# A change to a kernel

A Trainium2 kernel in raw Bass. Each change is traced through the code before it is run; then its result is given, and at the end why.

## The inputs

From the reference program:

~~~python
kernel_name = 'mk_hybrid_d2_jaxref_r8_174a96'
~~~

The reference program's inputs, by name, type and shape:

~~~text
L0_attn_a_x: float32 [2, 1024, 128]
L0_attn_a_Wq: float32 [1024, 128]
L0_attn_a_Wk: float32 [256, 128]
L0_attn_a_Wv: float32 [256, 128]
L0_attn_a_Wo: float32 [128, 1024]
L0_attn_a_qA: float32 [8, 128]
L0_attn_a_qB: float32 [1024, 8]
L0_attn_a_kA: float32 [8, 128]
L0_attn_a_kB: float32 [256, 8]
L0_attn_a_vA: float32 [8, 128]
L0_attn_a_vB: float32 [256, 8]
L0_attn_a_oA: float32 [8, 1024]
L0_attn_a_oB: float32 [128, 8]
L0_attn_b_Wq: float32 [128, 128]
L0_attn_b_bq: float32 [128]
L0_attn_b_Wk: float32 [128, 128]
L0_attn_b_bk: float32 [128]
L0_attn_b_Wv: float32 [128, 128]
L0_attn_b_bv: float32 [128]
L0_attn_b_Wo: float32 [128, 128]
L0_attn_b_bo: float32 [128]
L0_ffn_gate_query: float32 [16, 128]
L0_ffn_log_temp: float32 []
L0_ffn_w1: float32 [16, 128, 512]
L0_ffn_b1: float32 [16, 512]
L0_ffn_w2: float32 [16, 512, 128]
L0_ffn_b2: float32 [16, 128]
L1_attn_a_Wq: float32 [128, 128]
L1_attn_a_Wk: float32 [128, 128]
L1_attn_a_Wv: float32 [128, 128]
L1_attn_a_Wo: float32 [128, 128]
L1_attn_b_time_decay: float32 [128]
L1_attn_b_time_first: float32 [128]
L1_attn_b_time_mix_k: float32 [1, 1, 128]
L1_attn_b_time_mix_v: float32 [1, 1, 128]
L1_attn_b_time_mix_r: float32 [1, 1, 128]
L1_attn_b_W_key: float32 [128, 128]
L1_attn_b_W_value: float32 [128, 128]
L1_attn_b_W_receptance: float32 [128, 128]
L1_attn_b_W_output: float32 [128, 128]
L1_ffn_ln1_w: float32 [128]
L1_ffn_c_attn_w: float32 [128, 384]
L1_ffn_c_proj_w: float32 [128, 128]
L1_ffn_ln2_w: float32 [128]
L1_ffn_router_w: float32 [128, 8]
L1_ffn_w1: float32 [128, 2048]
L1_ffn_w2: float32 [2048, 128]
~~~

## The kernel

This version passes the check below. Parts that the changes do not touch are left out, as marked.

~~~python
from contextlib import ExitStack, contextmanager
import concourse.bass as bass
from concourse import mybir
import numpy as np
F32 = mybir.dt.float32
U32 = mybir.dt.uint32
BF16 = mybir.dt.bfloat16
F32R = mybir.dt.float32r
ALU = mybir.AluOpType
ACT = mybir.ActivationFunctionType
AX = mybir.AxisListType.X
P = 128
B, T = 2, 1024
NT = T // P
TT = B * NT
N = B * T
HALF = 512
MASKED = -1.0e30
NQ, NKV, HD, RANK = 16, 4, 64, 8
REP = NQ // NKV
LORA_SCALE = 16 / RANK
NH, HD8 = 16, 8
# ... lines 23 to 27 left out
class Stage:
    def __init__(self, nc, ctx):
        self.nc, self.ctx = nc, ctx
        self.pool = [ctx.enter_context(nc.semaphore(f"stage_sem{n}")) for n in range(26)]
        self.names = {}
    def sb(self, name, shape, dt=F32):
        self.names[name] = self.names.get(name, 0) + 1
        if self.names[name] > 1:
            name = f"{name}_{self.names[name]}"
        return self.ctx.enter_context(self.nc.sbuf_tensor(name, shape, dt))
@contextmanager
def phase(S, n_sems):
    sems = S.pool[:n_sems]
    with S.nc.Block() as block:
        yield block, sems
    nums = [s.num for s in sems]
    S.nc.multi_engine_barrier(list(S.nc.engines), sems_to_clear=range(min(nums), max(nums) + 1))
class Chain:
    def __init__(self, eng, sem):
        self.eng, self.sem, self.n = eng, sem, 0
# ... lines 48 to 53 left out
    def link(self, ins):
        self.mark(ins)
        self.wait()
def load(S, pairs):
    with phase(S, 1) as (block, (landed,)):
        @block.sync
        def _(sp):
            for dst, src in pairs:
                sp.dma_start(dst, src).then_inc(landed, 16)
            sp.wait_ge(landed, 16 * len(pairs))
def layer_norm(S, src, wcol=None):
# ... lines 65 to 90 left out
        def _(act):
            act.wait_ge(var_ready, 1)
            act.activation(S.rstd[:], S.rstd[:], ACT.Sqrt).then_inc(std_ready, 1)
            for g in range(TT // 4):
                act.wait_ge(tp_ready, g + 1)
                act.activation(S.XTf[:, g * HALF:(g + 1) * HALF], S.PS[:, g % 2, :], ACT.Copy,
                               scale=1.0 if wcol is None else wcol).then_inc(tp_read, 1)
class Unit:
    def __init__(self, chains, dst, bias=None, add_scale=None, rows=P, func=None, scale=None,
                 row_bias=None):
        self.chains, self.dst, self.bias, self.add_scale, self.rows = chains, dst, bias, add_scale, rows
        self.func, self.scale, self.row_bias = func, scale, row_bias
def products(S, units):
    on_dve = [u.add_scale is not None or u.row_bias is not None or (n % 2 == 0 and u.func is None) for n, u in enumerate(units)]
    before = [sum(on_dve[:n + 1]) for n in range(len(units))]
    def used(u):
        return max(sl.stop for sl, _ in u.chains)
# ... lines 108 to 148 left out
def channel_units(S, w, dst, src=None, bias=None, func=None, scale=None):
# ... lines 150 to 152 left out
def token_units(S, w, dst, src=None, add_scale=None, bias=None):
    src = S.XTf if src is None else src
    units = []
# ... lines 156 to 160 left out
def units_of(nk):
    out = []
    for side in range(2):
        js = range(4 * side, 4 * side + 4)
        for kt in range(nk(js[-1])):
            out.append((side, kt, P * next(n for n, j in enumerate(js) if nk(j) > kt)))
    return out
# ... lines 168 to 171 left out
def schedule(nh, nk, lead, group, row_sums, after):
    units, groups = units_of(nk), row_groups(nk)
    L = max(len(units), 5)
    behind = (2 * L + 4 if len(groups) < NT else L + L // 2 + 1) if lead else 0
    at = [[] for _ in range(nh * L + behind + 12)]
# ... lines 177 to 187 left out
        for u, (side, kt, c0) in enumerate(units):
# ... lines 189 to 197 left out
def attention(S, F, nh, nk, tri, use_max):
    units, groups = units_of(nk), row_groups(nk)
    nu, nr, lead, PS = len(units), len(groups), use_max, S.PS
    at = schedule(nh, nk, lead, F.group, F.row_sums, F.after)
    BUFS, BUFP = 4, S.Pt.shape[1]
    with phase(S, 26) as (block, sems):
        (v_step, rows_ready, max_done, split_done, c_split, c_turned, c_copied, cols_ready, exp_done, hi_act, hi_dve,
         lo_pool, lo_dve, pv_done, div_step, divided, row_summed, spread_done) = sems[:18]
        loaded, c_loaded = sems[18:22], sems[22:26]
# ... lines 207 to 233 left out
        def c_psum(h):
            return rows_bank(("turn", h, 0), 64)[0:F.parts_rows, :].bitcast(BF16)
# ... lines 236 to 261 left out
        def _(pool):
            def values(h):
                if h < F.n_values:
                    if h >= F.v_bufs:
                        pool.wait_ge(pv_done, (h - F.v_bufs + 1) * nu)
                    F.prepare_v(pool, h, v_step)
            values(0)
            values(1)
            for events in at:
                for what, h, i in events:
                    U = h * nu + i
# ... lines 273 to 277 left out
        def _(pe):
# ... lines 279 to 292 left out
            for events in at:
                for what, h, i in events:
# ... lines 295 to 314 left out
                    elif what == "cols":
                        side, kt, c0 = units[i]
                        U = h * nu + i
# ... lines 318 to 329 left out
                        bank = PS[:, banks[U % len(banks)], :]
                        ins = F.cols_mm(pe, h, kt, bank[:, c0:HALF], side * HALF + c0, (side + 1) * HALF, hid is None)
                        if hid is not None:
                            ins = pe.matmul(bank[:, hid[0]], S.ident_b[:], hid[1], start=False, stop=True,
                                            skip_group_check=True)
# ... lines 335 to 338 left out
                    elif what == "values_hi":
                        side, kt, c0 = units[i]
                        U = h * nu + i
# ... lines 342 to 346 left out
                        if whole(U):
                            pe.wait_ge(exp_done, U + 1)
                            pe.matmul(out, F.v_tile(h, kt).bitcast(F32), S.Pt[:, U % BUFP, c0:HALF], start=start,
                                      stop=(h + 1) % F.group == 0 and kt == nk(4 * side + 3) - 1,
                                      skip_group_check=True).then_inc(pv_done, 1)
                        else:
                            hi_made(pe, U)
                            pe.matmul(out, F.v_tile(h, kt), S.Ph[:, U % BUFP, c0:HALF], start=start, stop=False,
                                      skip_group_check=True)
                    elif what == "values_lo" and not whole(h * nu + i):
                        side, kt, c0 = units[i]
                        U = h * nu + i
                        lo_made(pe, U)
                        pe.matmul(PS[0:F.m, 6 + side, c0:HALF], F.v_tile(h, kt), S.Pl[:, U % BUFP, c0:HALF],
                                  start=False, stop=(h + 1) % F.group == 0 and kt == nk(4 * side + 3) - 1,
                                  skip_group_check=True).then_inc(pv_done, 1)
        @block.vector
        def _(dve):
            own = Chain(dve, split_done)
# ... lines 366 to 373 left out
            for events in at:
                for what, h, i in events:
# ... lines 376 to 395 left out
                    elif what == "split":
                        U, c0 = h * nu + i, units[i][2]
                        if maker(U, F.hi_every, "act") == "dve":
                            dve.wait_ge(exp_done, U + 1)
                            if U >= BUFP:
                                dve.wait_ge(pv_done, U - BUFP + 1)
                            dve.tensor_copy(S.Ph[:, U % BUFP, c0:HALF], S.Pt[:, U % BUFP, c0:HALF]).then_inc(hi_dve, 1)
                        if maker(U, F.lo_every, "pool") == "dve":
                            lo_part(dve, U, c0, lo_dve)
                    elif what == "divide":
                        dve.wait_ge(pv_done, h * nu + last_unit(units, i) + 1)
# ... lines 407 to 412 left out
        def _(act):
            for events in at:
                for what, h, i in events:
                    if what == "cols":
                        side, kt, c0 = units[i]
                        U = h * nu + i
                        act.wait_ge(cols_ready, U + 1)
                        if U >= BUFP:
                            act.wait_ge(pv_done, U - BUFP + 1)
                        b, bank = U % BUFP, PS[:, banks[U % len(banks)], c0:HALF]
                        if maker(U, F.hi_every, "act") == "act":
                            act.activation(S.Ph[:, b, c0:HALF], bank, ACT.Exp).then_inc(hi_act, 1)
                        act.activation(S.Pt[:, b, c0:HALF], bank, ACT.Exp).then_inc(exp_done, 1)
                    elif what == "row_sum":
                        j = groups[i][0]
                        act.wait_ge(max_done, h * nr + i + 1)
                        if i == 0 and h >= 2:
                            act.wait_ge(c_turned, h - 1)
                        if h or i:
# ... lines 432 to 516 stand in the diff
                    xb = chunks[n][0]
# ... lines 518 to 541 stand in the diff
    group, n_load, n_values, v_bufs, v_steps, m = 1, 0, 1, 1, 2, P
    row_sums, parts_rows, n_c = True, 6 * NT, 2
    whole_every, hi_every, lo_every = 0, 4, 3
    after = 3, 4, 1
    def __init__(self, S, Kh, Kl, V, OT):
        self.S, self.Kh, self.Kl, self.V, self.OT = S, Kh, Kl, V, OT
    def rows_mm(self, pe, h, j, out, c0, c1, stop):
        q = self.S.Qw[:, h, j * P:(j + 1) * P]
        b = h // REP
        pe.matmul(out, q, self.Kh[:, b, c0:c1], start=True, stop=False, skip_group_check=True)
        return pe.matmul(out, q, self.Kl[:, b, c0:c1], start=False, stop=stop, skip_group_check=True)
    def cols_mm(self, pe, h, kt, out, q0, q1, stop):
        q, b = self.S.Qw[:, h, q0:q1], h // REP
        pe.matmul(out, self.Kh[:, b, kt * P:(kt + 1) * P], q, start=True, stop=False, skip_group_check=True)
        pe.matmul(out, self.Kl[:, b, kt * P:(kt + 1) * P], q, start=False, stop=False, skip_group_check=True)
        return pe.matmul(out, self.S.ones_b[:], self.S.crow[:, h % 4, q0:q1], start=False, stop=stop, skip_group_check=True)
    def c_rows(self, h):
        return [self.S.crow[0:3, h % 4, :], self.S.irow[0:3, h % 4, :]]
    def prepare_v(self, pool, h, step):
        hi, lo, v = self.S.Vm[:, :, :, 0:HD], self.S.Vm[:, :, :, HD:P], self.V[:, :, :, 0:HD]
        pool.tensor_copy(hi, v).then_inc(step, 1)
        pool.wait_ge(step, 1)
        pool.tensor_tensor(lo, v, hi.bitcast(F32), ALU.subtract).then_inc(step, 1)
    def v_tile(self, h, kt):
        return self.S.Vm[:, h // REP, kt, :]
    def spread(self, pe, h, side, out):
        return pe.matmul(out, self.S.ones_b[:], self.S.irow[:, h % 4, side * HALF:(side + 1) * HALF], start=True, stop=True)
    def divide(self, dve, h, side, step, divided, inv):
        S, n, ch = self.S, 2 * h + side, slice(HD * (h % 2), HD * (h % 2 + 1))
        bank, o = S.PS[:, 6 + side, :], S.Ou[ch, side, :]
        dve.tensor_copy(o, bank[HD:P, :]).then_inc(step, 1)
        dve.wait_ge(step, 2 * n + 1)
        dve.tensor_tensor(o, bank[0:HD, :], o, ALU.add).then_inc(step, 1)
        dve.wait_ge(step, 2 * n + 2)
        dve.tensor_tensor(self.OT[ch, h // REP, h % REP // 2, side * HALF:(side + 1) * HALF], o, inv[ch, :], ALU.mult).then_inc(divided, 1)
def attention_l0a(S, D):
    with ExitStack() as ctx:
        outer, S.ctx = S.ctx, ctx
        V = S.sb("l0a_v", [P, B, NT, P])
        Kh, Kl = S.sb("l0a_kh", [P, B, T], F32R), S.sb("l0a_kl", [P, B, T], F32R)
        S.Qw = S.sb("l0a_qw", [P, B * REP, T], F32R)
        S.crow, S.irow = S.sb("l0a_crow", [P, 4, T], BF16), S.sb("l0a_irow", [P, 4, T], BF16)
        S.Vm, S.Ou = S.sb("l0a_vm", [P, B, NT, P], F32R), S.sb("l0a_ou", [P, 2, HALF])
        S.idle = S.sb("l0a_idle", [P, T], BF16)
# ... lines 586 to 588 left out
        OT = S.sb("l0a_ot", [P, B, 2, T])
# ... lines 590 to 593 left out
            def _(pool):
                pool.memset(S.crow[:], 0.0)
                pool.memset(S.irow[:], 0.0)
        with S.nc.Fori(0, NKV) as g:
# ... lines 598 to 604 left out
            with ExitStack() as S.ctx:
# ... lines 606 to 608 left out
                for b in range(B):
                    heads = [(slice(HD * (h % 2), HD * (h % 2 + 1)), S.Qw[0:HD, REP * b + h, :], S.Qw[HD:P, REP * b + h, :])
# ... lines 611 to 615 left out
            Vf, units = V.rearrange("p b t c -> p (b t) c"), []
# ... lines 617 to 624 left out
            units = []
# ... lines 626 to 632 left out
        S.ctx = outer
def rope_project(S, x, jobs, cosT, sinT, t_cos, t_sin, t_sum, t_hi):
    units = [(job, n) for job in jobs for n in range(T // HALF)]
    with phase(S, 6) as (block, (bank_ready, bank_read, summed, hi_done, lo_done, copied)):
        @block.tensor
        def _(pe):
            for u, ((b, w, ws, scale, targets), n) in enumerate(units):
                if u >= 2:
                    pe.wait_ge(bank_read, 2 * (u - 1))
                xn = x[:, b, n * HALF:(n + 1) * HALF]
                pe.matmul(S.PS[:, 2 * (u % 2), :], w, xn, start=True, stop=True)
                pe.matmul(S.PS[:, 2 * (u % 2) + 1, :], ws, xn, start=True, stop=True).then_inc(bank_ready, 1)
        @block.vector
        def _(dve):
# ... lines 647 to 653 left out
            for u, ((b, w, ws, scale, targets), n) in enumerate(units):
                t0 = n * HALF
# ... lines 656 to 666 left out
        def _(pool):
            for u, ((b, w, ws, scale, targets), n) in enumerate(units):
                pool.wait_ge(bank_read, 2 * (u + 1))
                if u >= 2:
                    pool.wait_ge(lo_done, u - 1)
                    pool.wait_ge(copied, u - 1)
                pool.tensor_tensor(t_sum[:, u % 2, :], t_cos[:, u % 2, :], t_sin[:, u % 2, :], ALU.add).then_inc(summed, 1)
        @block.scalar
        def _(act):
            for u, ((b, w, ws, scale, targets), n) in enumerate(units):
                act.wait_ge(summed, u + 1)
                act.activation(t_hi[:, u % 2, :], t_sum[:, u % 2, :], ACT.Copy, scale=scale).then_inc(hi_done, 1)
                for ch, hi, lo in targets:
                    ins = act.activation(hi[:, n * HALF:(n + 1) * HALF], t_sum[ch, u % 2, :], ACT.Copy, scale=scale)
                ins.then_inc(copied, 1)
def moe_l0(S, D):
    with ExitStack() as ctx:
        outer, S.ctx = S.ctx, ctx
        tA, dA = S.sb("snk_t", [P, NT, B * E0]), S.sb("snk_d", [P, NT, B * E0])
        R = B * E0
# ... lines 687 to 691 left out
        diag = S.sb("diag_tmp", [P, 2, P])
# ... lines 693 to 705 left out
        PS = S.PS
# ... lines 707 to 841 left out
        with phase(S, 4) as (block, (h_ready, gelu_done, eo_ready, eo_read)):
# ... lines 843 to 876 left out
            def _(pool):
                for s in range(NS - POOL_SLOTS, NS):
                    pool.tensor_scalar(OHT[:, s, :], S.iota[:], idxc[:, s:s + 1], gc[:, s:s + 1],
                                       ALU.is_equal, ALU.mult)
            @block.vector
            def _(dve):
                for q in range(4):
                    for s in range(q * (NS - POOL_SLOTS) // 4, (q + 1) * (NS - POOL_SLOTS) // 4):
                        dve.tensor_scalar(OHT[:, s, :], S.iota[:], idxc[:, s:s + 1], gc[:, s:s + 1],
                                          ALU.is_equal, ALU.mult)
                    dve.wait_ge(eo_ready, 4 * (q + 1))
                    for b in range(B):
                        dve.tensor_tensor(EO[:, b, q, :], PS[:, 2 + 2 * (q % 2) + b, 0:P], b2[:, q, :],
                                          ALU.add).then_inc(eo_read, 1)
        units = []
        for b in range(B):
            for t4 in range(NT // 4):
                chains = [(slice(k * P, (k + 1) * P),
                           [(OHT[:, b * 4 + q, (4 * t4 + k) * P:(4 * t4 + k + 1) * P], EO[:, b, q, :]) for q in range(4)])
                          for k in range(4)]
                t0 = b * NT + 4 * t4
                units.append(Unit(chains, S.X[:, t0:t0 + 4, :].rearrange("p t c -> p (t c)"), add_scale=1.0))
        products(S, units)
        S.ctx = outer
# ... lines 901 to 907 stand in the diff
            norm, half_bo = S.sb("l0b_norm", [P, 4, NT, NH]), S.sb("l0b_half_bo", [P, P])
            products(S, token_units(S, w["q"], QKt[:, 0], bias=bias[:, 0, :]) + token_units(S, w["k"], QKt[:, 1], bias=bias[:, 1, :])
                     + token_units(S, w["v"], V.rearrange("p (t c) -> p t c", c=P), bias=bias[:, 2, :]))
            chunks = [(QKt[:, i, NT * b:NT * (b + 1), :], (Q, K)[i][:, b * T:(b + 1) * T]) for i in range(2) for b in range(B)]
            with phase(S, 9) as (block, (squared, summed, rooted, inverse, done, divided, turned, copied, halved)):
                @block.scalar
                def _(act):
                    for c, (x, out) in enumerate(chunks):
                        act.activation(sq[:, c], x, ACT.Square).then_inc(squared, 1)
                    for c in range(4):
                        act.wait_ge(summed, c + 1)
                        act.activation(norm[:, c], norm[:, c], ACT.Sqrt).then_inc(rooted, 1)
                    for c, (x, out) in enumerate(chunks):
                        act.wait_ge(turned, c + 1)
                        banks = S.PS[:, 2 * (c % 2):2 * (c % 2) + 2, :].rearrange("p a c -> p (a c)")
                        act.activation(out, banks, ACT.Copy).then_inc(copied, 1)
                @block.vector
                def _(dve):
                    ch = Chain(dve, done)
                    def total(c):
                        dve.wait_ge(squared, c + 1)
                        dve.tensor_reduce(norm[:, c], sq[:, c].rearrange("p t (h e) -> p t h e", e=HD8), AX,
                                          ALU.add).then_inc(summed, 1)
                    total(0)
                    for c, (x, out) in enumerate(chunks):
# ... lines 933 to 937 left out
                        heads = x.rearrange("p t (h e) -> p t h e", e=HD8)
                        dve.scalar_tensor_tensor(heads, heads, L0B_SCALE if c < B else 1.0,
                                                 norm[:, c].unsqueeze(3).to_broadcast([P, NT, NH, HD8]), ALU.mult,
                                                 ALU.mult).then_inc(divided, 1)
                @block.tensor
                def _(pe):
                    for c, (x, out) in enumerate(chunks):
                        pe.wait_ge(divided, c + 1)
                        if c >= 2:
                            pe.wait_ge(copied, c - 1)
                        for t in range(NT):
                            m = pe.transpose(S.PS[:, 2 * (c % 2) + t // 4, t % 4 * P:(t % 4 + 1) * P], x[:, t, :], S.ident[:])
                        m.then_inc(turned, 1)
                @block.gpsimd
                def _(pool):
                    pool.tensor_scalar(half_bo[:], bias[:, 3, :], 0.5, None, ALU.mult).then_inc(halved, 1)
# ... lines 954 to 970 stand in the diff
    with ExitStack() as ctx:
        outer, S.ctx = S.ctx, ctx
        Y = S.sb("l1f_y", [P, TT, P])
        with phase(S, 1) as (block, (copied,)):
            @block.vector
            def _(dve):
                dve.tensor_copy(Y[:], S.XN[:]).then_inc(copied, 1)
# ... lines 978 to 988 stand in the diff
        moe_l1(S, D, Y)
        with phase(S, 1) as (block, (added,)):
            @block.vector
            def _(dve):
                dve.tensor_tensor(S.X[:], S.X[:], Y[:], ALU.add).then_inc(added, 1)
        S.ctx = outer
def moe_l1(S, D, Y):
    lo, ex = S.sb("rt_l", [P, TT, E1]), S.sb("rt_e", [P, TT, E1])
    mx, sm = S.sb("rt_m", [P, TT]), S.sb("rt_s", [P, TT])
    t8, i8, if8 = S.sb("rt_t8", [P, TT, 8]), S.sb("rt_i8", [P, TT, 8], U32), S.sb("rt_f8", [P, TT, 8])
    gate, g2 = S.sb("rt_g", [P, TT, E1]), S.sb("rt_g2", [P, TT, E1])
    H = S.sb("l1f_h", [P, 4, N])
    W1, W2 = S.sb("l1f_w1", [P, 2, 2 * F1]), S.sb("l1f_w2", [P, 2, 4, P])
    PS = S.PS
    def load_pair(sp, i, pair, landed):
        sp.dma_start(W1[:, i, :], D["l1f_w1"][pair]).then_inc(landed, 16)
        sp.dma_start(W2[:, i, :, :], D["l1f_w2"][pair].rearrange("(f p) c -> p f c", p=P)).then_inc(landed, 16)
    with phase(S, 5) as (block, (routed, shifted, exped, done, first)):
        @block.sync
        def _(sp):
            load_pair(sp, 0, 0, first)
            sp.wait_ge(first, 32)
        psr = PS[:, 0, 0:TT * E1].rearrange("p (t e) -> p t e", e=E1)
        @block.tensor
        def _(pe):
            for t in range(TT):
                m = pe.matmul(psr[:, t, :], S.XTf[:, t * P:(t + 1) * P], S.w["router"], start=True, stop=True)
            m.then_inc(routed, 1)
        @block.scalar
        def _(act):
            act.wait_ge(shifted, 1)
            act.activation(ex[:], lo[:], ACT.Exp).then_inc(exped, 1)
        @block.vector
        def _(dve):
            ch = Chain(dve, done)
            def wide(x):
# ... lines 1025 to 1050 left out
            def _(sp):
                load_pair(sp, 1, body * 2 + 1, landed)
                sp.wait_ge(y_ready, 8)
                load_pair(sp, 0, body * 2 + 2, following)
                sp.wait_ge(landed, 32)
                sp.wait_ge(following, 32)
# ... lines 1057 to 1079 left out
            def _(act):
                for u in range(32):
                    f, n = divmod(u % 16, 4)
                    act.wait_ge(h_ready, u + 1)
                    if u == 16:
                        act.wait_ge(y_ready, 8)
                    act.activation(H[:, f, n * HALF:(n + 1) * HALF], PS[:, u % 4, :], ACT.Gelu).then_inc(gelu_done, 1)
# ... lines 1087 to 1098 left out
def rwkv(S, D):
    with ExitStack() as ctx:
        outer, S.ctx = S.ctx, ctx
# ... lines 1102 to 1104 left out
        K, V, R = (S.sb(f"rw_{x}", [P, N]) for x in "kvr")
# ... lines 1106 to 1121 left out
            def _(act):
                act.activation(wdec[:], S.tdecay[:], ACT.Exp).then_inc(to_act, 1)
# ... lines 1124 to 1126 left out
            def _(act):
                for i in range(3):
                    act.activation(split_b(mixes[i]), Xs[:, :, 1:T1], ACT.Copy, scale=S.tmix[:, i:i + 1]).then_inc(scaled, 1)
            @block.vector
            def _(dve):
                for i in range(3):
                    dve.wait_ge(scaled, i + 1)
                    out = split_b(mixes[i])
                    dve.scalar_tensor_tensor(out, Xs[:, :, 0:T], om[:, i:i + 1], out, ALU.mult, ALU.add)
        products(S, [unit for name, dst, src in (("k", K, mix), ("v", V, A), ("r", R, Bc))
                     for unit in channel_units(S, S.w["rwkv"][name], dst, src=src, func=ACT.Sigmoid if name == "r" else None)])
# ... lines 1138 to 1191 left out
        S.ctx = outer
SQUARES = ["l0b_q", "l0b_k", "l0b_v", "l0b_o", "l1a_q", "l1a_k", "l1a_v", "l1a_o", "c_proj",
           "rw_k", "rw_v", "rw_r", "rw_o"]
PACKED = [(n, P) for n in SQUARES + ["ident", "hidden", "hidden_t", "group", "ones"]] + [
# ... lines 1196 to 1199 left out
        S = Stage(nc, ctx)
        S.X, S.XN = S.sb("x_res", [P, TT, P]), S.sb("x_norm", [P, TT, P])
        S.XTf = S.sb("x_norm_t", [P, N])
        S.stats, S.mv, S.rstd = S.sb("ln_stats", [P, TT, 6]), S.sb("ln_mv", [P, TT, 2]), S.sb("ln_rstd", [P, TT])
        S.PS = ctx.enter_context(nc.psum_tensor("psum_banks", [P, 8, HALF], F32))
        packed, c0, at = S.sb("packed", [P, sum(w for _, w in PACKED)]), 0, {}
        for name, w in PACKED:
            at[name], c0 = packed[:, c0:c0 + w], c0 + w
        S.ident, S.group, S.ones, S.iota, S.tokid = (at[x] for x in ("ident", "group", "ones", "iota", "tokid"))
        S.ln1, S.ln2, S.tmix, S.tdecay, S.tfirst = (at[x] for x in ("ln1", "ln2", "tmix", "tdecay", "tfirst"))
        S.gq = at["gq"]
        S.rowmask = S.sb("rowmask", [P, 4, 96])
        S.ident_b, S.ones_b, S.tri_q = (S.sb(x, [P, P], BF16) for x in ("ident_b", "ones_b", "tri_q"))
        S.tri_k = S.sb("tri_k", [P, HALF], BF16)
        S.w = {"L0_attn_b": {x: at[f"l0b_{x}"] for x in "qkvo"}, "L1_attn_a": {x: at[f"l1a_{x}"] for x in "qkvo"},
               "c_attn": at["c_attn"], "c_proj": at["c_proj"], "router": at["router"],
               "rwkv": {x: at[f"rw_{x}"] for x in "kvro"}}
        S.b_rows = S.sb("b_rows", [P, 4, P])
        S.ltemp = S.sb("ltemp", [P, 1])
        S.nmax, S.cs, S.ct = S.sb("neg_max", [P, 2, NT]), S.sb("c_split", [P, 2, 6, NT], BF16), S.sb("c_turned", [6 * NT, 2, P], BF16)
        S.rsum = S.sb("row_sums", [P, 2, NT])
        S.q_parts, S.k_parts = (nc.dram_tensor(n, (NH, 3, HD8, B, T), BF16).ap() for n in ("q_parts", "k_parts"))
# ... lines 1222 to 1227 left out
            def _(dve):
                dve.memset(S.ones_b[:], 1.0)
                dve.tensor_copy(S.ident_b[:], S.ident[:])
                dve.tensor_copy(S.tri_q[:], at["hidden"])
                dve.tensor_copy(S.tri_k.rearrange("p (r q) -> p r q", q=P), at["hidden_t"].unsqueeze(1).to_broadcast([P, 4, P]))
# ... lines 1233 to 1238 left out
            def _(sp):
                sp.dma_start(out.rearrange("(t p) c -> p t c", p=P), S.X[:]).then_inc(stored, 16)
                sp.wait_ge(stored, 16)
# ... lines 1242 to 1247 left out
    cols = []
    for g in range(NKV):
        q, k, v = [], [], []
        for pair in range(2):
# ... lines 1252 to 1254 left out
        for order in (half, swap):
# ... lines 1256 to 1290 left out
    inv = (f(1) / np.power(f(10000.0), np.arange(0, HD, 2, dtype=f) / f(HD))).astype(f)
# ... lines 1292 to 1307 left out
~~~

## The check

Each version is built for the chip and then run in the instruction-level simulator with its race detector on. The run must end, and the outputs must be finite and agree with the reference within bounds. A version can fail by a data race, a semaphore race, a deadlock, NaN or inf, wrong values, a read of memory that it has not written, or a refusal by the build. The simulator fills memory that was never written with NaN and refuses most reads of bytes that still belong to an earlier tile.

## Change 1, to the kernel above

~~~diff
--- before.py
+++ after.py
@@ -432,85 +432,288 @@
                             act.wait_ge(row_summed, h * nr + i)
                         act.activation(S.idle[:], rows_bank(("rows", h, i), T), ACT.Exp, bias=S.nmax[:, h % 2, j:j + 1],
                                        accum_out=S.rsum[:, h % 2, j:j + 1]).then_inc(row_summed, 1)
+PBUFS, LAG = 4, 2
+def row_jobs(nk):
+    if nk(NT - 1) == 1:
+        return [("window", (i,), 0) for i in range(4)]
+    wide = [("wide", (i,), j) for j in (7, 6, 5, 4) for i in range(4)]
+    small = [("two", (a, a + 1), j) for j in (3, 2) for a in (0, 2)] + [("four", (0, 1, 2, 3), j) for j in (1, 0)]
+    out = []
+    for n, job in enumerate(wide):
+        out.append(job)
+        if n % 3 == 1 and small:
+            out.append(small.pop(0))
+    return out + small
+def side_jobs(ng, nu, nk, use_max, lead):
+    steps = [[] for _ in range(ng * nu + LAG + 5)]
+    if use_max:
+        per, last = row_jobs(nk), max(1, nu - 3)
+        for g in range(ng):
+            if g < lead:
+                steps[0] += [("rows", g, job) for job in per] + [("turn", g, 0)]
+            else:
+                s0 = 1 + (g - lead) * nu
+                for n, job in enumerate(per):
+                    steps[s0 + n * last // len(per)].append(("rows", g, job))
+                steps[s0 + last].append(("turn", g, 0))
+    units = units_of(nk)
+    for g in range(ng):
+        for side in range(2):
+            steps[1 + g * nu + last_unit(units, side) + LAG + 2].append(("divide", g, side))
+    return steps
+def four_heads(S, AO, nk, tri, use_max, SLOTS):
+    units, PS, nu, ng = units_of(nk), S.PS, len(units_of(nk)), B * NH // 4
+    lead = 0 if not use_max else 2 if nu < 4 else 1
+    steps = side_jobs(ng, nu, nk, use_max, lead)
+    order = [e for events in steps for e in events]
+    number = {e: n for n, e in enumerate(order)}
+    last_rows = {g: max((n for n, e in enumerate(order) if e[0] == "rows" and e[1] == g), default=-1) for g in range(ng)}
+    hpe, base, width = (1, 4, 2 * HALF) if use_max else (2, 2, HALF)
+    K = 75 if use_max else 72
+    total = ng * nu
+    def masked_units(U):
+        return sum(meets(units[V % nu]) for V in range(U + 1))
+    def meets(unit):
+        side, kt, _ = unit
+        return tri == "window" or 4 * side <= kt < 4 * side + 4
+    with phase(S, 19) as (block, sems):
+        (cols_ready, exp_done, masked, pv_done, evicted, job_ready, job_read, split_done, c_split, c_copied,
+         summed) = sems[:11]
+        loaded, c_loaded = sems[11:15], sems[15:19]
+        def pair(e, w):
+            m = number[e] % 2
+            return PS.rearrange("p a c -> p (a c)")[:, m * width:m * width + w]
+        def c_psum(g):
+            return pair(("turn", g, 0), 64)[0:96, :].bitcast(BF16)
+        def slot(g, i):
+            return 4 * (g % SLOTS) + i
+        @block.sync
+        def _(sp):
+            def load_group(g):
+                if g >= SLOTS:
+                    sp.wait_ge(cols_ready, (g - SLOTS + 1) * nu * 4 // hpe)
+                b, h0 = divmod(4 * g, NH)
+                for i in range(4):
+                    for part in range(3):
+                        sp.dma_start(S.Qst[24 * part:24 * (part + 1), slot(g, i), :],
+                                     S.q_parts[h0 + i, part, :, b, :].unsqueeze(0).to_broadcast([3, HD8, T])).then_inc(loaded[g % SLOTS], 16)
+                    sp.dma_start(S.Kst[0:72, slot(g, i), :],
+                                 S.k_parts[h0 + i, :, :, b, :].rearrange("j r t -> (j r) t").unsqueeze(0).to_broadcast([3, 24, T])).then_inc(loaded[g % SLOTS], 16)
+            def load_c(g):
+                sp.wait_ge(c_copied, g + 1)
+                for part in range(3):
+                    sp.dma_start(S.Qst[72 + part:73 + part, slot(g, 0):slot(g, 0) + 4, :],
+                                 S.ct[32 * part:32 * (part + 1), g % 2, :]).then_inc(c_loaded[g % SLOTS], 16)
+            for g in range(min(SLOTS, ng)):
+                load_group(g)
+            for g in range(ng):
+                if use_max:
+                    if g == 0:
+                        for early in range(lead):
+                            load_c(early)
+                    if g + lead < ng:
+                        load_c(g + lead)
+                if g + SLOTS < ng:
+                    load_group(g + SLOTS)
+        @block.tensor
+        def _(pe):
+            def cols(U, i):
+                (g, u), n = divmod(U, nu), (4 * U + i) // hpe
+                side, kt, c0 = units[u]
+                if i == 0 and u == 0:
+                    pe.wait_ge(loaded[g % SLOTS], 256 * (g // SLOTS + 1))
+                    if use_max:
+                        pe.wait_ge(c_loaded[g % SLOTS], 48 * (g // SLOTS + 1))
+                if i % hpe == 0 and n >= 2:
+                    pe.wait_ge(exp_done, n - 1)
+                m = pe.matmul(PS[:, base + n % 2 * hpe + i % hpe, c0:HALF], S.Kst[0:K, slot(g, i), kt * P:(kt + 1) * P],
+                              S.Qst[0:K, slot(g, i), side * HALF + c0:(side + 1) * HALF], start=True,
+                              stop=not (use_max and meets(units[u])), skip_group_check=True)
+                if use_max and meets(units[u]):
+                    c1 = HALF if tri == "window" else c0 + P
+                    m = pe.matmul(PS[:, base + n % 2 * hpe + i % hpe, c0:c1], S.ident_b[:], S.tri_k[:, 0:c1 - c0], start=False,
+                                  stop=True, skip_group_check=True)
+                if i % hpe == hpe - 1:
+                    m.then_inc(cols_ready, 1)
+            def values(U):
+                g, u = divmod(U, nu)
+                side, kt, c0 = units[u]
+                b, h0 = divmod(4 * g, NH)
+                pe.wait_ge(exp_done, 4 * (U + 1) // hpe)
+                if not use_max and meets(units[u]):
+                    pe.wait_ge(masked, masked_units(U))
+                if kt == 0 and g >= 1:
+                    pe.wait_ge(evicted, 2 * (g - 1) + side + 1)
+                for i in range(4):
+                    m = pe.matmul(PS[32 * i:32 * (i + 1), 6 + side, c0:HALF], S.Vx[:, NT * b + kt, h0 + i, :],
+                                  S.Pt[:, U % PBUFS, i, c0:HALF], start=kt == 0, stop=u == last_unit(units, side),
+                                  skip_group_check=True)
+                m.then_inc(pv_done, 1)
+            def scores(e):
+                _, g, (kind, heads, j) = e
+                if number[e] == 0 or order[number[e] - 1][:2] != ("rows", g):
+                    pe.wait_ge(loaded[g % SLOTS], 256 * (g // SLOTS + 1))
+                where = pair(e, 2 * HALF)
+                def piece(i, jq, at, w, first):
+                    return pe.matmul(where[:, at:at + w], S.Qst[0:72, slot(g, i), jq * P:(jq + 1) * P],
+                                     S.Kst[0:72, slot(g, i), 0:w], start=first, stop=False, skip_group_check=True)
+                def hide(out, n):
+                    return pe.matmul(out, S.ident_b[:], S.tri_q[:].unsqueeze(1).to_broadcast([P, n, P]), start=False, stop=True,
+                                     skip_group_check=True)
+                if kind == "wide":
+                    w = (j + 1) * P
+                    pe.matmul(where[:, 0:HALF], S.Qst[0:72, slot(g, heads[0]), j * P:(j + 1) * P],
+                              S.Kst[0:72, slot(g, heads[0]), 0:HALF], start=True, stop=True, skip_group_check=True)
+                    pe.matmul(where[:, HALF:w], S.Qst[0:72, slot(g, heads[0]), j * P:(j + 1) * P],
+                              S.Kst[0:72, slot(g, heads[0]), HALF:w], start=True, stop=False, skip_group_check=True)
+                    m = hide(where[:, w - P:w].unsqueeze(1), 1)
+                elif kind == "two":
+                    w = (j + 1) * P
+                    for n, i in enumerate(heads):
+                        piece(i, j, HALF * n, w, True)
+                        m = hide(where[:, HALF * n + w - P:HALF * n + w].unsqueeze(1), 1)
+                elif kind == "four":
+                    w = (j + 1) * P
+                    by = HALF // w
+                    for n0 in range(0, 4, by):
+                        for n in range(n0, n0 + min(by, 4)):
+                            piece(heads[n], j, w * n, w, n == n0)
+                        m = hide(where[:, w * n0:w * n0 + HALF].rearrange("p (n c) -> p n c", c=w)[:, :, w - P:w], by)
+                else:
+                    for side in range(2):
+                        for n in range(4):
+                            piece(heads[0], 4 * side + n, HALF * side + P * n, P, n == 0)
+                        m = hide(where[:, HALF * side:HALF * (side + 1)].rearrange("p (n c) -> p n c", c=P), 4)
+                return m
+            def side_job(e):
+                n = number[e]
+                if n >= 2:
+                    pe.wait_ge(job_read, n - 1)
+                if e[0] == "rows":
+                    m = scores(e)
+                elif e[0] == "turn":
+                    pe.wait_ge(c_split, e[1] + 1)
+                    m = pe.transpose(c_psum(e[1]), S.cs[:, e[1] % 2].rearrange("p a j -> p (a j)"), S.ident_b[:])
+                else:
+                    out = 2 * e[1] + e[2]
+                    pe.wait_ge(evicted, out + 1)
+                    for t in range(4):
+                        m = pe.transpose(pair(e, HALF)[:, t * P:(t + 1) * P], S.Oc[:, out % 2, t * P:(t + 1) * P], S.ident[:])
+                m.then_inc(job_ready, 1)
+            for s, events in enumerate(steps):
+                U = s - 1
+                if 0 <= U < total:
+                    cols(U, 0)
+                    cols(U, 1)
+                if 0 <= U - LAG < total:
+                    values(U - LAG)
+                if 0 <= U < total:
+                    cols(U, 2)
+                    cols(U, 3)
+                for e in events:
+                    side_job(e)
+        @block.scalar
+        def _(act):
+            for s in range(len(steps)):
+                U = s - 1
+                if 0 <= U < total:
+                    side, kt, c0 = units[U % nu]
+                    if U >= PBUFS:
+                        act.wait_ge(pv_done, U - PBUFS + 1)
+                    for i in range(0, 4, hpe):
+                        n = (4 * U + i) // hpe
+                        act.wait_ge(cols_ready, n + 1)
+                        bank = base + n % 2 * hpe
+                        act.activation(S.Pt[:, U % PBUFS, i:i + hpe, c0:HALF], PS[:, bank:bank + hpe, c0:HALF], ACT.Exp).then_inc(exp_done, 1)
+                V = U - LAG - 1
+                if 0 <= V < total:
+                    (g, u), side = divmod(V, nu), units[V % nu][0]
+                    if u == last_unit(units, side):
+                        out = 2 * g + side
+                        act.wait_ge(pv_done, V + 1)
+                        if out >= 2:
+                            act.wait_ge(job_read, number["divide", (out - 2) // 2, out % 2] + 1)
+                        act.activation(S.Oc[:, out % 2, :], PS[:, 6 + side, :], ACT.Copy).then_inc(evicted, 1)
+        @block.gpsimd
+        def _(pool):
+            if not use_max:
+                for U in range(total):
+                    side, kt, c0 = units[U % nu]
+                    if meets(units[U % nu]):
+                        pool.wait_ge(exp_done, 4 * (U + 1) // hpe)
+                        block_of = S.Pt[:, U % PBUFS, :, c0:c0 + P]
+                        pool.affine_select(block_of, block_of, pattern=[[0, 4], [1, P]], compare_op=ALU.is_ge, fill=0.0, base=0,
+                                           channel_multiplier=-1).then_inc(masked, 1)
+        @block.vector
+        def _(dve):
+            own = Chain(dve, split_done)
+            def parts(g):
+                x, out = S.nmax[:, g % 2].rearrange("p i j -> p (i j)"), S.cs[:, g % 2]
+                dve.wait_ge(job_read, last_rows[g] + 1)
+                own.link(dve.tensor_copy(out[:, 0, :], x))
+                own.link(dve.tensor_tensor(x, x, out[:, 0, :], ALU.subtract))
+                own.link(dve.tensor_copy(out[:, 1, :], x))
+                own.link(dve.tensor_tensor(x, x, out[:, 1, :], ALU.subtract))
+                dve.tensor_copy(out[:, 2, :], x).then_inc(c_split, 1)
+            for events in steps:
+                for e in events:
+                    n, (what, g, job) = number[e], e
+                    if what == "rows":
+                        kind, heads, j = job
+                        dve.wait_ge(job_ready, n + 1)
+                        w = (j + 1) * P
+                        if kind == "window":
+                            scores, out = pair(e, 2 * HALF).rearrange("p (j k) -> p j k", k=P), S.nmax[:, g % 2, heads[0], :]
+                        elif kind == "two":
+                            scores, out = pair(e, 2 * HALF).rearrange("p (n k) -> p n k", n=2)[:, :, 0:w], S.nmax[:, g % 2, heads[0]:heads[1] + 1, j]
+                        else:
+                            scores = pair(e, len(heads) * w).rearrange("p (n k) -> p n k", k=w)
+                            out = S.nmax[:, g % 2, heads[0]:heads[-1] + 1, j]
+                        dve.tensor_reduce(out, scores, AX, ALU.max, negate=True).then_inc(job_read, 1)
+                        if n == last_rows[g]:
+                            parts(g)
+                    elif what == "turn":
+                        dve.wait_ge(job_ready, n + 1)
+                        if g >= 2:
+                            dve.wait_ge(c_loaded[(g - 2) % SLOTS], 48 * ((g - 2) // SLOTS + 1))
+                        dve.tensor_copy(S.ct[0:96, g % 2, :], c_psum(g)).then_inc(c_copied, 1)
+                        dve.wait_ge(c_copied, g + 1)
+                        dve.sem_inc(job_read, 1)
+                    else:
+                        side, (b, h0) = job, divmod(4 * g, NH)
+                        out = 2 * g + side
+                        dve.wait_ge(job_ready, n + 1)
+                        bank = pair(e, HALF).rearrange("p (t i r) -> p t i r", i=4, r=32)
+                        inv = S.rinv[:, out % 2]
+                        dve.reciprocal(inv, bank[:, :, :, HD8]).then_inc(summed, 1)
+                        dve.wait_ge(summed, out + 1)
+                        t0 = NT * b + 4 * side
+                        dve.tensor_tensor(AO[:, t0:t0 + 4, HD8 * h0:HD8 * (h0 + 4)].rearrange("p t (i d) -> p t i d", d=HD8),
+                                          bank[:, :, :, 0:HD8], inv.unsqueeze(3).to_broadcast([P, 4, 4, HD8]),
+                                          ALU.mult).then_inc(job_read, 1)
 def last_unit(units, side):
     return max(u for u, x in enumerate(units) if x[0] == side)
-class NarrowHeads:
-    group, n_load, n_values, v_bufs, v_steps, m = 4, 4, B * NH, 4, 1, 96
-    row_sums, parts_rows, n_c = False, 3 * NT, 1
-    def __init__(self, S, parts, OT, use_max):
-        self.after = (3, 4, 1) if use_max else (4, 6, 1)
-        self.whole_every, self.hi_every, self.lo_every = (0, 0, 3) if use_max else (0, 2, 2)
-        self.S, self.parts, self.OT = S, parts, OT
-    def load(self, sp, h, sem):
-        (qp, kp), (b, h0) = self.parts, divmod(h, NH)
-        for i in range(3):
-            sp.dma_start(self.S.Qst[24 * i:24 * (i + 1), h % 4, :],
-                         qp[h0, i, :, b, :].unsqueeze(0).to_broadcast([3, HD8, T])).then_inc(sem, 16)
-        sp.dma_start(self.S.Kst[0:72, h % 4, :],
-                     kp[h0, :, :, b, :].rearrange("j r t -> (j r) t").unsqueeze(0).to_broadcast([3, 24, T])).then_inc(sem, 16)
-    def rows_mm(self, pe, h, j, out, c0, c1, stop):
-        S = self.S
-        return pe.matmul(out, S.Qst[0:96, h % 4, j * P:(j + 1) * P], S.Kst[0:96, h % 4, c0:c1], start=True, stop=stop,
-                         skip_group_check=True)
-    def cols_mm(self, pe, h, kt, out, q0, q1, stop):
-        S = self.S
-        return pe.matmul(out, S.Kst[:, h % 4, kt * P:(kt + 1) * P], S.Qst[:, h % 4, q0:q1], start=True, stop=stop,
-                         skip_group_check=True)
-    def c_rows(self, h):
-        return [self.S.Qst[96:99, h % 4, :]]
-    def prepare_v(self, pool, h, step):
-        S, c, (b, h0) = self.S, HD8 * (h % 4), divmod(h, NH)
-        to = S.Vm[:, h % 4, :, 0:64].rearrange("p t (i c) -> p t i c", i=2)[:, :, :, c:c + HD8]
-        pool.tensor_copy(to, S.Vs[:, b, :, :, HD8 * h0:HD8 * (h0 + 1)]).then_inc(step, 1)
-    def v_tile(self, h, kt):
-        return self.S.Vm[:, h % 4, kt, :]
-    def divide(self, dve, h, side, step, divided):
-        S, (b, g) = self.S, divmod(h // 4, NH // 4)
-        n, cols, ch = 2 * (h // 4) + side, slice(side * HALF, (side + 1) * HALF), slice(32 * g, 32 * (g + 1))
-        bank, last = S.PS[:, 6 + side, :], g == NH // 4 - 1
-        done = 2 * n + 4 * b + 2 * (last and side)
-        if done:
-            dve.wait_ge(step, done)
-        dve.tensor_copy(S.Ou[ch, side, :], bank[32:64, :]).then_inc(step, 1)
-        dve.tensor_copy(S.Rs[ch, side, :], bank[64:96, :]).then_inc(step, 1)
-        dve.wait_ge(step, done + 1)
-        dve.tensor_tensor(S.Ou[ch, side, :], bank[0:32, :], S.Ou[ch, side, :], ALU.add).then_inc(divided, 1)
-        if last:
-            dve.wait_ge(step, done + 2)
-            dve.reciprocal(S.Rs[:, side, :], S.Rs[:, side, :]).then_inc(step, 1)
-            dve.wait_ge(step, done + 3)
-            dve.wait_ge(divided, n + 1)
-            dve.tensor_tensor(self.OT[:, b, cols], S.Ou[:, side, :], S.Rs[:, side, :], ALU.mult).then_inc(step, 1)
 def split_heads(S, jobs, V):
     chunks = [(split_b(x)[:, b, :], dst, b) for x, dst in jobs for b in range(B)]
     order = [(n, i) for pair in (range(0, 2), range(2, 4)) for i in range(3) for n in pair]
     made = {ni: k + 1 for k, ni in enumerate(order)}
     left = {ni: k + 1 for k, ni in enumerate(ni for ni in order if ni[1] < 2)}
-    with phase(S, 5) as (block, (part_done, rest_done, stored, zeroed, v_hi)):
+    with phase(S, 4) as (block, (part_done, rest_done, stored, zeroed)):
         @block.gpsimd
         def _(pool):
-            pool.memset(S.Kst[64:128, :, :], 0.0).then_inc(zeroed, 1)
+            pool.memset(S.Vx[:], 0.0).then_inc(zeroed, 1)
             pool.wait_ge(zeroed, 1)
-            pool.memset(S.Kst[96:99, :, :], 1.0).then_inc(zeroed, 1)
-            pool.wait_ge(zeroed, 2)
-            for h in (0, 1):
-                pool.tensor_copy(S.Vm[:, h, :, :], S.rowmask[:, h:h + 1, :].to_broadcast([P, NT, 96]))
+            pool.memset(S.Vx[:, :, :, HD8:HD8 + 1], 1.0)
             for b in range(B):
-                pool.wait_ge(v_hi, b + 1)
-                pool.tensor_tensor(S.Vs[:, b, :, 1, :], V[:, b], S.Vs[:, b, :, 0, :].bitcast(F32), ALU.subtract)
+                pool.tensor_copy(S.Vx[:, NT * b:NT * (b + 1), :, 0:HD8], V[:, b].rearrange("p t (h e) -> p t h e", e=HD8))
         @block.scalar
         def _(act):
             for n, i in order:
                 if i:
                     act.wait_ge(rest_done, left[n, i - 1])
                 act.activation(S.parts[:, n, i, :], chunks[n][0], ACT.Copy).then_inc(part_done, 1)
-                if (n, i) in ((1, 0), (1, 1)):
-                    act.activation(S.Vs[:, i, :, 0, :], V[:, i], ACT.Copy).then_inc(v_hi, 1)
-            for h in (2, 3):
-                act.activation(S.Vm[:, h, :, :], S.rowmask[:, h:h + 1, :].to_broadcast([P, NT, 96]), ACT.Copy)
         @block.vector
         def _(dve):
-            dve.memset(S.Qst[64:128, :, :], 0.0)
             for n, i in order:
                 if i < 2:
                     dve.wait_ge(part_done, made[n, i])
@@ -518,24 +721,48 @@
                     dve.tensor_tensor(xb, xb, S.parts[:, n, i, :], ALU.subtract).then_inc(rest_done, 1)
         @block.sync
         def _(sp):
+            for row in range(72, 75):
+                sp.dma_start(S.Kst[row:row + 1, :, :], S.ones_b[0:S.Kst.shape[1] * NT, :]).then_inc(stored, 16)
             for n, i in order:
                 sp.wait_ge(part_done, made[n, i])
                 dst, b = chunks[n][1:]
                 sp.dma_start(dst[:, i, :, b, :], S.parts[:, n, i, :]).then_inc(stored, 16)
-            sp.wait_ge(stored, 16 * len(order))
-def narrow_attention(S, Q, K, V, OT, nk, tri, use_max):
+            sp.wait_ge(stored, 16 * (len(order) + 3))
+def turn_tokens(S, AO, OT):
+    with phase(S, 3) as (block, (turned, dve_read, act_read)):
+        @block.tensor
+        def _(pe):
+            for g in range(TT // 4):
+                for k in range(4):
+                    m = pe.transpose(S.PS[:, g, k * P:(k + 1) * P], AO[:, 4 * g + k, :], S.ident[:])
+                m.then_inc(turned, 1)
+        @block.vector
+        def _(dve):
+            for g in range(0, TT // 4, 2):
+                dve.wait_ge(turned, g + 1)
+                dve.tensor_copy(OT[:, g * HALF:(g + 1) * HALF], S.PS[:, g, :]).then_inc(dve_read, 1)
+        @block.scalar
+        def _(act):
+            for g in range(1, TT // 4, 2):
+                act.wait_ge(turned, g + 1)
+                act.activation(OT[:, g * HALF:(g + 1) * HALF], S.PS[:, g, :], ACT.Copy).then_inc(act_read, 1)
+def narrow_attention(S, Q, K, V, nk, tri, use_max):
     with ExitStack() as ctx:
         outer, S.ctx = S.ctx, ctx
-        S.Qst, S.Kst = S.sb("q_stack", [P, 4, T], BF16), S.sb("k_stack", [P, 4, T], BF16)
-        S.parts = S.sb("parts", [P, 4, 3, T], BF16)
-        S.Vm = S.sb("v_masked", [P, 4, NT, 96], F32R)
-        S.Rs, S.Ou = S.sb("sum_inv", [P, 2, HALF]), S.sb("o_sum", [P, 2, HALF])
-        S.Pt, S.Ph, S.Pl = (S.sb(n, [P, 7, HALF], dt) for n, dt in (("probs", F32), ("probs_hi", F32R), ("probs_lo", F32R)))
-        S.Vs = S.sb("v_split", [P, B, NT, 2, P], F32R)
-        V = V.rearrange("p (b t c) -> p b t c", b=B, c=P)
-        split_heads(S, [(Q, S.q_parts), (K, S.k_parts)], V)
-        attention(S, NarrowHeads(S, (S.q_parts, S.k_parts), split_b(OT), use_max), B * NH, nk, tri, use_max)
+        SLOTS = 4 if len(units_of(nk)) < 4 else 3
+        S.Qst, S.Kst = S.sb("q_stack", [P, 4 * SLOTS, T], BF16), S.sb("k_stack", [P, 4 * SLOTS, T], BF16)
+        S.Vx = S.sb("v_ones", [P, TT, NH, 32])
+        AO = K.rearrange("p (t c) -> p t c", c=P)
+        with ExitStack() as S.ctx:
+            S.parts = S.sb("parts", [P, 4, 3, T], BF16)
+            split_heads(S, [(Q, S.q_parts), (K, S.k_parts)], V.rearrange("p (b t c) -> p b t c", b=B, c=P))
+        with ExitStack() as S.ctx:
+            S.Pt, S.Oc, S.rinv = S.sb("probs", [P, PBUFS, 4, HALF]), S.sb("o_sum", [P, 2, HALF]), S.sb("sum_inv", [P, 2, 4, 4])
+            S.nmax, S.cs, S.ct = S.sb("neg_max4", [P, 2, 4, NT]), S.sb("c_split4", [P, 2, 3, 4 * NT], BF16), S.sb("c_turned4", [P, 2, P], BF16)
+            four_heads(S, AO, nk, tri, use_max, SLOTS)
+        turn_tokens(S, AO, Q)
         S.ctx = outer
+    return Q
 def split_b(t):
     return t.rearrange("p (b t) -> p b t", b=B)
 class WideHeads:
@@ -901,7 +1128,7 @@
 def attention_l0b(S, D):
     with ExitStack() as ctx:
         outer, S.ctx = S.ctx, ctx
-        Q, K, V, OT = (S.sb(f"l0b_{x}", [P, N]) for x in "qkvo")
+        Q, K, V = (S.sb(f"l0b_{x}", [P, N]) for x in "qkv")
         w, bias = S.w["L0_attn_b"], S.b_rows
         with ExitStack() as S.ctx:
             QKt, sq = S.sb("l0b_qk_t", [P, 2, TT, P]), S.sb("l0b_sq", [P, 4, NT, P])
@@ -954,17 +1181,17 @@
                     pool.wait_ge(halved, 1)
                     pool.tensor_tensor(S.X[:], S.X[:], half_bo[:].unsqueeze(1).to_broadcast([P, TT, P]), ALU.add)
         S.ctx = ctx
-        narrow_attention(S, Q, K, V, OT, lambda j: j + 1, "diag", False)
+        OT = narrow_attention(S, Q, K, V, lambda j: j + 1, "diag", False)
         products(S, token_units(S, w["o"], S.X, src=OT, add_scale=0.5))
         S.ctx = outer
 def attention_l1a(S, D):
     with ExitStack() as ctx:
         outer, S.ctx = S.ctx, ctx
-        Q, K, V, OT = (S.sb(f"l1a_{x}", [P, N]) for x in "qkvo")
+        Q, K, V = (S.sb(f"l1a_{x}", [P, N]) for x in "qkv")
         w = S.w["L1_attn_a"]
         products(S, channel_units(S, w["q"], Q, scale=HD8 ** -0.5) + channel_units(S, w["k"], K)
                  + token_units(S, w["v"], V.rearrange("p (t c) -> p t c", c=P)))
-        narrow_attention(S, Q, K, V, OT, lambda j: 1, "window", True)
+        OT = narrow_attention(S, Q, K, V, lambda j: 1, "window", True)
         products(S, token_units(S, w["o"], S.X, src=OT, add_scale=1.0))
         S.ctx = outer
 def block_l1(S, D):
@@ -978,11 +1205,11 @@
         layer_norm(S, Y, wcol=S.ln1[:])
         with ExitStack() as inner:
             S.ctx = inner
-            Q, K, V, OT = (S.sb(f"l1f_{x}", [P, N]) for x in "qkvo")
+            Q, K, V = (S.sb(f"l1f_{x}", [P, N]) for x in "qkv")
             wa = S.w["c_attn"]
             products(S, channel_units(S, wa[:, 0:P], Q, scale=HD8 ** -0.5) + channel_units(S, wa[:, P:2 * P], K)
                      + token_units(S, wa[:, 2 * P:3 * P], V.rearrange("p (t c) -> p t c", c=P)))
-            narrow_attention(S, Q, K, V, OT, lambda j: j + 1, "diag", True)
+            OT = narrow_attention(S, Q, K, V, lambda j: j + 1, "diag", True)
             products(S, token_units(S, S.w["c_proj"], Y, src=OT, add_scale=1.0))
         S.ctx = ctx
         layer_norm(S, Y, wcol=S.ln2[:])
~~~

### Trace

1. Hunks in order.
 - Hunk 1 adds `row_jobs`, `side_jobs` and `four_heads` (19 semaphores, all eight banks) and drops `NarrowHeads`. `split_heads` now builds `Vx` in place of `Vs`/`Vm` and drops `v_hi`.
 - Hunk 2 adds three DMAs of ones into `Kst[72:75]`, then `turn_tokens`. `narrow_attention` gets new tiles, `AO` laid over `K`, and returns `Q`.
 - Hunks 3 to 5: the three callers drop their `OT` tile and take the returned one.

2. Space. The old narrow tiles in KiB: Q/K/V/OT 32, Qst+Kst 16, parts 24, Vm 12, Rs+Ou 8, three probs 42, Vs 16, which is 150, plus `Y` 8 in `block_l1`: 158 beside the base. The new worst is l1a with SLOTS=4: QKV 24, stacks 64, Vx 32, Pt 32, Oc 4, smalls about 1.25, which is 157.25. `block_l1` with SLOTS=3 needs 24+48+32+37.25+8 = 149.25. Neither exceeds the peak that already fitted.

3. Are PSUM banks shared? With `use_max`: `base=4, hpe=1` puts cols in banks 4 and 5, and `pair` of width 1024 uses 0-1 or 2-3. Without it, cols use 2-3 or 4-5 and `pair` uses 0 or 1. Values use 6 and 7. All are disjoint.

4. Staging. `split_heads` has `pool.memset(S.Vx[:], 0.0)`, a wait, ones at column 8, then V in columns 0:8, disjoint from the ones. Columns 9 to 31 stay zero, so no NaN reaches Oc. `ones_b[0:Kst.shape[1]*NT]` is 128 x 128 = 16x1024 for 16 slots and 96 x 128 = 12x1024 for 12, so counts agree. `stored` ends at 16*(12+3), and `made`/`left` are unchanged. No remaining wait needs `v_hi`.

5. Loads. Each group issues 4 heads x (3+1) DMAs x 16 = 256, matching `256 * (g // SLOTS + 1)`. Reload waits `cols_ready >= (g-SLOTS+1)*nu*4//hpe`: for the window, g=4 waits 8, all of group 0's cols. The row jobs of group 0 were earlier on PE, and matmuls complete in order, so no reader remains. Rows 72:75 are read only at K=75, and `load_c` writes them with 48 increments; its ct source of 32x128 equals 4x1024. For slot reuse, `load_c(4)` (loop g=2) follows `load_group(4)` (loop g=0), which closes the write hazard.

6. Cols and exp. n runs 4U+i with `hpe=1`; `wait_ge(exp_done, n-1)` frees the bank of n-2. ACT waits `pv_done >= U-3` before reusing Pt[U%4], last read by values(U-4). PE issues values(U-2) between cols 1 and 2 and waits for exp of U-2. For U=4, exp needs pv_done 1, from values(0) at PE's U=2: no cycle.

7. Values. The `start=kt == 0` unit has c0=0 on both sides, so the full 512 columns are overwritten in each quadrant. The four outputs start at partitions 0, 32, 64 and 96: distinct column tiles, with zero regions per bank and quadrant on the Trainium skill's PSUM page. Later units with c0>0 accumulate on a covered range. Both operands are fp32.

8. Does eviction race or lock? ACT evicts V at U=V+3 after `pv_done >= V+1`. The next group's kt=0 waits `evicted >= 2(g-1)+side+1`. Window with U'=4 (g=2, side 0): it needs evicted 3, that is out=2, evicted at ACT's U=5; PE's values(4) comes at U=6, after cols(5), which that ACT step needs. Oc reuse waits for divide out-2, placed at step V+3 against ACT's step V+4. The last divide is at ng*nu+4, within length ng*nu+7.

9. Masking without max. Pool waits for all exps of U, then keeps q-k >= 0 in the block at c0. Side 1, kt=5 gives c0=128, the diagonal block. PE waits `masked_units(U)`, for U=0 one. Pool touches SBUF only.

10. Side-job handshake. Job n writes pair n%2 after `job_read >= n-1`, so job n-2 has been read. DVE waits `job_ready >= n+1`. Each rows and divide job increments job_read on its last PSUM reader. The turn job waits for its own copy's completion (`c_copied, g+1`) before `sem_inc`, so that release is not early. `parts(g)` waits `last_rows[g]+1`, and each in-place step is linked. PE's turn waits `c_split`, which DVE raises before it asks for that turn: no cycle.

11. Row-job shapes. "four" at j=1: w=256, by=2; heads 0,1 in one bank, 2,3 in the next, `start` only on the first of each bank, disjoint columns, so later pieces overwrite clear bits. "two" at j=3 fills 512 each. "wide" at j=7 splits at HALF. "window" reads 8 blocks into `nmax[:, g%2, i, :]`. All 32 maxima per group are written before `parts` reads them.

12. Does lead order lock SP? Window: rows of group 4 are at step 5, needing `load_group(4)`, which follows `load_c(2)`; turn 2 is at step 2 and cols(0) end at step 2. Diagonal: turn 1 is at step 10, cols of group 1 at step 13, and rows of group 3 start at step 25, after group 0's cols ended at 12. ct[g%2] reuse waits for c_loaded of g-2; the next increment on that semaphore comes at least one turn later.

13. Output. Transposed Oc is (t, i, r). The reciprocal of r=8 is waited by `summed`. The multiply has one PSUM input and three free dims. AO covers t0=8b+4side for all heads; K is dead after the previous phase. `turn_tokens` uses banks 0 to 3, even ones for DVE and odd ones for ACT, each behind `turned`.

14. `narrow_attention` leaves `S.nmax`, `S.cs` and `S.ct` pointing at its own tiles. Would wide attention then read wrong shapes? Only if l0a ran after one of the three callers of `narrow_attention`; the call order stands in left-out lines, so this rests open and is not guessed at.

15. Weighing: no counted wait fails and no pair of accesses is unordered. The riskiest new access is the SP reload of Q/K slots beside row jobs and cols, closed by `sp.wait_ge(cols_ready, ...)`. Residual doubt lies in the rebound `S.nmax` and in the builder's acceptance of the new calls. The forecast is that it passes.

Verdict before the run: it passes the check (chance of passing: 77 in 100).

### Result

The version passed the check. It also gave the right result on a Trainium2 chip.

## Why change 1 passed

A near version produced NaN or inf:

~~~text
NonfiniteError: dt.float32@psum_banks_set+2048:[[4096, 128], [1, 512]]_acted has 1054 nonfinite elements, 1.6082763671875%
~~~

From that version to this one:

~~~diff
--- before.py
+++ after.py
@@ -528,5 +528,10 @@
                     pe.wait_ge(exp_done, n - 1)
                 m = pe.matmul(PS[:, base + n % 2 * hpe + i % hpe, c0:HALF], S.Kst[0:K, slot(g, i), kt * P:(kt + 1) * P],
-                              S.Qst[0:K, slot(g, i), side * HALF + c0:(side + 1) * HALF], start=True, stop=True)
+                              S.Qst[0:K, slot(g, i), side * HALF + c0:(side + 1) * HALF], start=True,
+                              stop=not (use_max and meets(units[u])), skip_group_check=True)
+                if use_max and meets(units[u]):
+                    c1 = HALF if tri == "window" else c0 + P
+                    m = pe.matmul(PS[:, base + n % 2 * hpe + i % hpe, c0:c1], S.ident_b[:], S.tri_k[:, 0:c1 - c0], start=False,
+                                  stop=True, skip_group_check=True)
                 if i % hpe == hpe - 1:
                     m.then_inc(cols_ready, 1)
@@ -536,5 +541,5 @@
                 b, h0 = divmod(4 * g, NH)
                 pe.wait_ge(exp_done, 4 * (U + 1) // hpe)
-                if meets(units[u]):
+                if not use_max and meets(units[u]):
                     pe.wait_ge(masked, masked_units(U))
                 if kt == 0 and g >= 1:
@@ -632,13 +637,12 @@
         @block.gpsimd
         def _(pool):
-            for U in range(total):
-                side, kt, c0 = units[U % nu]
-                if not meets(units[U % nu]):
-                    continue
-                pool.wait_ge(exp_done, 4 * (U + 1) // hpe)
-                n = HALF // P if tri == "window" else 1
-                block_of = S.Pt[:, U % PBUFS, :, c0:c0 + n * P]
-                pool.affine_select(block_of, block_of, pattern=[[0, 4], [0, n], [1, P]] if n > 1 else [[0, 4], [1, P]],
-                                   compare_op=ALU.is_ge, fill=0.0, base=0, channel_multiplier=-1).then_inc(masked, 1)
+            if not use_max:
+                for U in range(total):
+                    side, kt, c0 = units[U % nu]
+                    if meets(units[U % nu]):
+                        pool.wait_ge(exp_done, 4 * (U + 1) // hpe)
+                        block_of = S.Pt[:, U % PBUFS, :, c0:c0 + P]
+                        pool.affine_select(block_of, block_of, pattern=[[0, 4], [1, P]], compare_op=ALU.is_ge, fill=0.0, base=0,
+                                           channel_multiplier=-1).then_inc(masked, 1)
         @block.vector
         def _(dve):
~~~

With `use_max`, the row jobs take each maximum after `hide` has added `S.tri_q`, so it covers visible keys only. A hidden key's score can lie far above it. The exponent is therefore safe only if hidden scores are lowered before ACT reads the bank. `cols` does that: the score matmul leaves its group open with `stop=not (use_max and meets(units[u]))`, and `S.ident_b[:], S.tri_k[:, 0:c1 - c0]` adds the mask before `cols_ready`. The width is 512 for the window and 128 for the diagonal. The fill of `hidden_t` is left out; `MASKED = -1.0e30` is likely.

The near version closed the score matmul with `stop=True`, ran `ACT.Exp` on raw shifted scores and zeroed hidden entries only later, with Pool's `affine_select`. The message fits: offset 2048 is bank 4, 512 columns wide, the `use_max` layout with `hpe` 1; 1054 of 128 × 512 = 65536 is 1.608%. Likely these are overflows to inf at hidden keys; the message names neither layer nor sign.

Without a maximum, Pool still masks after `Exp`; the l0b q and k are normalised, which keeps those scores bounded. The rule, exponentiate only after masking when the shift is a masked maximum, comes from the code; the nonfinite check comes from the message. The near version on a chip: not run.

The trace in hindsight. The forecast was right. The recounted figures hold: 157.25 and 149.25 KiB, 256 and 48 increments, steps 5, 10, 13 and 25, and the last divide at `ng*nu+4`.

The trace did not reach the place that mattered most. Step 9 treats "Masking without max" only; steps 6 and 11 pass over the `S.tri_k` matmul and `hide`. Step 15 ranks the SP reload as riskiest, while the near version broke at `Exp`.

Step 14 rested on left-out lines. The pass settles for the check, and the chip's right result for that run, that the rebound `S.nmax` does no damage and the builder accepts the new calls.

To carry over. When a softmax change takes its maximum over masked scores, check that the same mask is added before the exponential; zeroing hidden entries afterwards leaves the exponential free to overflow.
